# A change to a kernel

A Trainium2 kernel in raw Bass. Each change is traced through the code before it is run; then its result is given, and at the end why.

## The inputs

From the reference program:

~~~python
kernel_name = 'mk_cond_seq_d1_seqx_r4_32abf0'
~~~

The reference program's inputs, by name, type and shape:

~~~text
x: float32 [4, 512, 256]
cond_1024: float32 [4, 256]
L0_cond_W_mod: float32 [256, 1536]
L0_cond_b_mod: float32 [1536]
L0_cond_W_qkv: float32 [256, 3072]
L0_cond_W_out: float32 [1024, 256]
L0_cond_b_out: float32 [256]
L0_cond_W1: float32 [256, 1024]
L0_cond_b1: float32 [1024]
L0_cond_W2: float32 [1024, 256]
L0_cond_b2: float32 [256]
~~~

## The kernel

This version passes the check below.

~~~python
from contextlib import ExitStack
import concourse.bass as bass
from concourse import mybir
F32 = mybir.dt.float32
F16 = mybir.dt.float16
I32 = mybir.dt.int32
ACT = mybir.ActivationFunctionType
ALU = mybir.AluOpType
AX = mybir.AxisListType
P = 128
EPS = 1e-5
WS = 64.0
RSQRT_MAGIC = 1597463007.0
def dit_block_kernel(nc, x, cond, W_mod, b_mod, W_qkv, W_out, b_out, W1, b1, W2, b2, out):
    B, T, D = x.shape
    COND = cond.shape[1]
    INNER = W_out.shape[0]
    MLP = W1.shape[1]
    DH = 64
    PAIRS = INNER // (2 * DH)
    NP = B * PAIRS
    QT = T // P
    KC = T // P
    DC = D // P
    CC = COND // P
    FC = MLP // P
    NT = B * QT
    assert T == 512 and D == 256 and COND == 256 and 2 * DH == P and QT == 4
    x_tiles = x.rearrange("b (t p) d -> p b t d", p=P)
    out_tiles = out.rearrange("b (t p) d -> p b t d", p=P)
    with ExitStack() as ctx:
        def sb(name, shape, dt):
            return ctx.enter_context(nc.sbuf_tensor(name, shape, dt))
        def sem(name):
            return ctx.enter_context(nc.semaphore(name))
        wqkv_hi = sb("wqkv_hi", [P, DC, 3, PAIRS, P], F16)
        wqkv_lo = sb("wqkv_lo", [P, DC, 3, PAIRS, P], F16)
        wout_hi = sb("wout_hi", [P, PAIRS, D], F16)
        wout_lo = sb("wout_lo", [P, PAIRS, D], F16)
        w1_hi = sb("w1_hi", [P, DC, MLP], F16)
        w1_lo = sb("w1_lo", [P, DC, MLP], F16)
        w2_hi = sb("w2_hi", [P, FC, D], F16)
        w2_lo = sb("w2_lo", [P, FC, D], F16)
        bias_rows = sb("bias_rows", [P, 2, D], F16)
        ones = sb("ones", [P, P], F16)
        ident = sb("ident", [P, P], F32)
        gates = sb("gates", [P, B, 2, D], F32)
        modT = sb("modT", [P, 8, B], F32)
        b1_col = sb("b1_col", [P, FC], F32)
        bmod_col = sb("bmod_col", [P, 6 * DC], F32)
        xnT_hi = sb("xnT_hi", [P, DC, B, T], F16)
        xnT_lo = sb("xnT_lo", [P, DC, B, T], F16)
        stats = sb("stats", [P, NT, 6], F32)
        mv = sb("mv", [P, NT, 2], F32)
        var = sb("var", [P, NT], F32)
        rstd = sb("rstd", [P, NT], F32)
        newton = sb("newton", [P, NT], F32)
        cond_sb = sb("cond_sb", [B, COND], F32)
        exp_c = sb("exp_c", [P, CC, B], F32)
        silu_c = sb("silu_c", [P, CC, B], F32)
        wait_bearer = sb("wait_bearer", [P, 1], F32)
        recip = sb("recip", [P, QT, 2], F32)
        one = sb("one", [P, 1], F32)
        neg_max = sb("neg_max", [P, 2, 2], F32)
        sums = sb("sums", [P, 2, QT, 2], F32)
        r1 = sb("r1", [P, 2 * NP * T], F16)
        o_hi = r1[:, 0:NP * T].rearrange("p (b h t) -> p b h t", b=B, h=PAIRS)
        o_lo = r1[:, NP * T:2 * NP * T].rearrange("p (b h t) -> p b h t", b=B, h=PAIRS)
        r1f = r1[:, :].bitcast(F32)
        at = [0]
        def stage(n):
            at[0] += n
            return r1f[:, at[0] - n:at[0]]
        wqkv_raw = stage(DC * 3 * INNER)
        wmod_raw = stage(CC * 6 * D).rearrange("p (c n) -> p c n", c=CC)
        wout_raw = stage(PAIRS * D)
        w1_raw = stage(DC * MLP)
        w2_raw = stage(FC * D)
        r2 = sb("r2", [P, 2 * 2 * 2 * KC * T], F16)
        probsT_hi = r2[:, 0:16 * T].rearrange("p (u h k q) -> p u h k q", u=2, h=2, k=KC)
        probsT_lo = r2[:, 16 * T:32 * T].rearrange("p (u h k q) -> p u h k q", u=2, h=2, k=KC)
        r2f = r2[:, :].bitcast(F32)
        x_all = r2f[:, 0:NT * D].rearrange("p (b t d) -> p b t d", b=B, t=QT)
        mod1 = r2f[:, NT * D:NT * D + 2 * T].rearrange("p (u t) -> p u t", u=2)
        silu_rep = r2f[:, NT * D + 2 * T:NT * D + 2 * T + CC * B * P].rearrange("p (c b m) -> p c b m", c=CC, b=B)
        bmod_rep = r2f[:, NT * D + 4 * T:NT * D + 5 * T].rearrange("p (g d) -> p g d", g=2)
        bias_raw = r2f[:, NT * D + 5 * T:NT * D + 6 * T].rearrange("p (g d) -> p g d", g=2)
        bias_hi = r2[:, 2 * (NT * D + 6 * T):2 * (NT * D + 6 * T) + 2 * D].rearrange("p (g d) -> p g d", g=2)
        h_hi = r2[:, 2 * NT * D:2 * NT * D + FC * T].rearrange("p (f t) -> p f t", f=FC)
        h_lo = r2[:, 2 * NT * D + FC * T:2 * NT * D + 2 * FC * T].rearrange("p (f t) -> p f t", f=FC)
        r3 = sb("r3", [P, 2, 2, T], F32)
        probs = r3
        mod2 = r3[:, 0, :, :]
        gelu_out = r3[:, 1, :, :]
        r4 = sb("r4", [P, 16 * T], F16)
        q2 = r4[:, 0:4 * T].rearrange("p (u h t) -> p u h t", u=2, h=2)
        k2_hi = r4[:, 4 * T:8 * T].rearrange("p (u h t) -> p u h t", u=2, h=2)
        k2_lo = r4[:, 8 * T:12 * T].rearrange("p (u h t) -> p u h t", u=2, h=2)
        q_hi, q_lo, k_hi, k_lo = (r4[:, (12 + i) * T:(13 + i) * T] for i in range(4))
        r4f = r4[:, :].bitcast(F32)
        xn2 = r4f[:, 0:2 * T].rearrange("p (t d) -> p t d", t=QT)
        scaled = r4f[:, 2 * T:4 * T].rearrange("p (h t d) -> p h t d", h=2, t=2)
        xn2T_hi = r4[:, 8 * T:10 * T].rearrange("p (c t) -> p c t", c=DC)
        xn2T_lo = r4[:, 10 * T:12 * T].rearrange("p (c t) -> p c t", c=DC)
        v_hi = sb("v_hi", [P, 2, KC, P], F16)
        v_lo = sb("v_lo", [P, 2, KC, P], F16)
        recip_rep = sb("recip_rep", [P, QT, 2, DH], F32)
        recip_T = sb("recip_T", [P, T], F32)
        o_norm = sb("o_norm", [P, T], F32)
        ps_scores = [ctx.enter_context(nc.psum_tensor(f"ps_scores{i}", [P, 2, T], F32)) for i in range(2)]
        ps_turn = ctx.enter_context(nc.psum_tensor("ps_turn", [P, 2, T], F32))
        ps_proj = ctx.enter_context(nc.psum_tensor("ps_proj", [P, T], F32))
        ps_vals = ctx.enter_context(nc.psum_tensor("ps_vals", [P, T], F32))
        ps_attn = ps_scores[0][:, :, :].rearrange("p k (t d) -> p k t d", t=2)
        ps_mlp = ps_scores[1][:, :, :].rearrange("p k (t d) -> p k t d", t=2)
        ps_hid = [ps_proj, ps_vals]
        cond_loaded = sem("cond_loaded")
        wmod_loaded = sem("wmod_loaded")
        x_loaded = [sem(f"x_loaded{b}") for b in range(B)]
        wqkv_loaded = sem("wqkv_loaded")
        wrest_loaded = sem("wrest_loaded")
        small_loaded = sem("small_loaded")
        consts_ready = sem("consts_ready")
        cond_turned = sem("cond_turned")
        exp_c_ready = sem("exp_c_ready")
        silu_ready = sem("silu_ready")
        mod_made = sem("mod_made")
        modT_ready = sem("modT_ready")
        gates_made = sem("gates_made")
        gates_read = sem("gates_read")
        xn_ready = sem("xn_ready")
        xn_turned = sem("xn_turned")
        mod1_ready = sem("mod1_ready")
        xnT_hi_ready = sem("xnT_hi_ready")
        xnT_lo_ready = sem("xnT_lo_ready")
        wqkv_hi_ready = sem("wqkv_hi_ready")
        wqkv_lo_ready = sem("wqkv_lo_ready")
        wrest_step = sem("wrest_step")
        wrest_ready = sem("wrest_ready")
        bias_hi_ready = sem("bias_hi_ready")
        bias_ready = sem("bias_ready")
        dve_chain = sem("dve_chain")
        k_made, k_hi_ready, k_lo_ready, k_spread = (sem(n) for n in ("k_made", "k_hi_ready", "k_lo_ready", "k_spread"))
        q_made, q_hi_ready, q_lo_ready, q_spread = (sem(n) for n in ("q_made", "q_hi_ready", "q_lo_ready", "q_spread"))
        v_made, v_hi_ready, v_lo_ready = (sem(n) for n in ("v_made", "v_hi_ready", "v_lo_ready"))
        scores_made = sem("scores_made")
        max_ready = sem("max_ready")
        probs_ready = sem("probs_ready")
        turned = sem("turned")
        turn_hi_ready = sem("turn_hi_ready")
        turn_lo_ready = sem("turn_lo_ready")
        vals_made = sem("vals_made")
        recip_ready = sem("recip_ready")
        recip_rep_ready = sem("recip_rep_ready")
        recip_turned = sem("recip_turned")
        recip_T_ready = sem("recip_T_ready")
        o_norm_ready = sem("o_norm_ready")
        o_hi_ready = sem("o_hi_ready")
        o_lo_ready = sem("o_lo_ready")
        xr_loaded = sem("xr_loaded")
        attn_made = sem("attn_made")
        attn_read = sem("attn_read")
        xn2_ready = sem("xn2_ready")
        xn2_turned = sem("xn2_turned")
        mod2_ready = sem("mod2_ready")
        xn2T_hi_ready = sem("xn2T_hi_ready")
        xn2T_lo_ready = sem("xn2T_lo_ready")
        hid_made = sem("hid_made")
        gelu_ready = sem("gelu_ready")
        h_hi_ready = sem("h_hi_ready")
        h_lo_ready = sem("h_lo_ready")
        mlp_made = sem("mlp_made")
        mlp_read = sem("mlp_read")
        y_ready = sem("y_ready")
        stored = sem("stored")
        def over_pairs(eng, pair):
            pair(0, 0)
            pair(1, 1)
            with eng.Fori(1, NP // 2 - 1) as i:
                pair(2 * i, 0)
                pair(2 * i + 1, 1)
            for j in (NP - 2, NP - 1, NP, NP + 1):
                pair(j, j % 2)
        def exists(j, back=0, ahead=0):
            return not isinstance(j, int) or 0 <= j - back + ahead < NP
        def over_batches(eng, body):
            body(0, False, False)
            with eng.Fori(1, B - 1) as b:
                body(b, True, False)
            body(B - 1, True, True)
        block = ctx.enter_context(nc.Block())
        @block.sync
        def _(sp):
            sp.dma_start(cond_sb[:, :], cond).then_inc(cond_loaded, 16)
            sp.dma_start(wmod_raw, W_mod.rearrange("(c p) n -> p c n", p=P)).then_inc(wmod_loaded, 16)
            for b in range(B):
                sp.dma_start(x_all[:, b, :, :], x_tiles[:, b, :, :]).then_inc(x_loaded[b], 16)
            with nc.allow_non_contiguous_dma(reason="bias vectors to columns"):
                sp.dma_start(bmod_col[:, :], b_mod.rearrange("(k p) -> p k", p=P)).then_inc(small_loaded, 16)
                sp.dma_start(b1_col[:, :], b1.rearrange("(k p) -> p k", p=P)).then_inc(small_loaded, 16)
            for g, k in ((0, 2), (1, 5)):
                row = b_mod[k * D:(k + 1) * D].rearrange("(a n) -> a n", a=1)
                sp.dma_start(bmod_rep[:, g, :], row.to_broadcast([P, D])).then_inc(small_loaded, 16)
            for g, b_row in ((0, b_out), (1, b2)):
                for part in (0, 32):
                    sp.dma_start(bias_raw[part:part + 1, g, :], b_row.rearrange("(a n) -> a n", a=1)).then_inc(small_loaded, 16)
            sp.dma_start(wqkv_raw.rearrange("p (c n) -> p c n", c=DC),
                         W_qkv.rearrange("(c p) n -> p c n", p=P)).then_inc(wqkv_loaded, 16)
            sp.dma_start(wout_raw.rearrange("p (c n) -> p c n", c=PAIRS),
                         W_out.rearrange("(c p) n -> p c n", p=P)).then_inc(wrest_loaded, 16)
            sp.dma_start(w1_raw.rearrange("p (c n) -> p c n", c=DC),
                         W1.rearrange("(c p) n -> p c n", p=P)).then_inc(wrest_loaded, 16)
            sp.dma_start(w2_raw.rearrange("p (c n) -> p c n", c=FC),
                         W2.rearrange("(c p) n -> p c n", p=P)).then_inc(wrest_loaded, 16)
            def spread_k(ready, u):
                sp.wait_ge(k_hi_ready, ready)
                sp.wait_ge(k_lo_ready, ready)
                for h in range(2):
                    for half in range(2):
                        for src, dst in ((k_hi, k2_hi), (k_lo, k2_lo)):
                            sp.dma_start(dst[DH * half:DH * (half + 1), u, h, :],
                                         src[DH * h:DH * (h + 1), :]).then_inc(k_spread, 16)
            def spread_q(ready, u):
                sp.wait_ge(q_hi_ready, ready)
                sp.wait_ge(q_lo_ready, ready)
                for h in range(2):
                    for half, src in ((0, q_hi), (1, q_lo)):
                        sp.dma_start(q2[DH * half:DH * (half + 1), u, h, :],
                                     src[DH * h:DH * (h + 1), :]).then_inc(q_spread, 16)
            spread_k(1, 0)
            spread_q(1, 0)
            def pair(j, u):
                if exists(j, ahead=1):
                    spread_k(j + 2, 1 - u)
                    spread_q(j + 2, 1 - u)
            over_pairs(sp, pair)
            sp.wait_ge(vals_made, KC * NP)
            sp.dma_start(x_all, x_tiles).then_inc(xr_loaded, 16)
            def store(b, before, last):
                for half in range(2):
                    sp.wait_ge(y_ready, 2 * b + half + 1)
                    sp.dma_start(out_tiles[:, b, 2 * half:2 * half + 2, :],
                                 x_all[:, b, 2 * half:2 * half + 2, :]).then_inc(stored, 16)
            over_batches(sp, store)
            sp.wait_ge(stored, 16 * 2 * B)
        @block.gpsimd
        def _(pool):
            nc.gpsimd.memset(ident[:, :], 0.0).then_inc(wrest_step, 1)
            nc.gpsimd.memset(ones[:, :], 1.0)
            nc.gpsimd.memset(one[:, :], 1.0)
            nc.gpsimd.memset(bias_rows[:, :, :], 0.0)
            pool.wait_ge(wrest_step, 1)
            nc.gpsimd.affine_select(out=ident[:, :], in_=ident[:, :], compare_op=ALU.not_equal, fill=1.0, base=0,
                                    pattern=[[-1, P]], channel_multiplier=1).then_inc(consts_ready, 1)
            pool.wait_ge(wrest_loaded, 48)
            n = 1
            for raw, hi, lo in ((wout_raw, wout_hi, wout_lo), (w1_raw, w1_hi, w1_lo), (w2_raw, w2_hi, w2_lo)):
                flat_hi = hi[:, :, :].rearrange("p c n -> p (c n)")
                flat_lo = lo[:, :, :].rearrange("p c n -> p (c n)")
                nc.gpsimd.tensor_scalar(raw, raw, WS, None, ALU.mult).then_inc(wrest_step, 1)
                pool.wait_ge(wrest_step, n + 1)
                nc.gpsimd.tensor_copy(flat_hi, raw).then_inc(wrest_step, 1)
                pool.wait_ge(wrest_step, n + 2)
                nc.gpsimd.tensor_tensor(flat_lo, raw, flat_hi, ALU.subtract).then_inc(wrest_ready, 1)
                n += 2
            def pair(j, u):
                if exists(j, back=1):
                    pool.wait_ge(recip_ready, j)
                    if exists(j, back=2):
                        pool.wait_ge(recip_turned, j - 1)
                    nc.gpsimd.tensor_tensor(recip_rep[:, :, :, :].rearrange("p t h d -> p (t h) d"),
                                            recip[:, :, :].rearrange("p t h -> p (t h)").unsqueeze(2).to_broadcast([P, 2 * QT, DH]),
                                            one[:, :].unsqueeze(2).to_broadcast([P, 2 * QT, DH]),
                                            ALU.mult).then_inc(recip_rep_ready, 1)
                if exists(j, back=2):
                    n = j - 2
                    b, h = (n // PAIRS, n % PAIRS)
                    pool.wait_ge(o_norm_ready, j - 1)
                    nc.gpsimd.tensor_copy(o_hi[:, b, h, :], o_norm[:, :]).then_inc(o_hi_ready, 1)
                    pool.wait_ge(o_hi_ready, j - 1)
                    nc.gpsimd.tensor_tensor(o_lo[:, b, h, :], o_norm[:, :], o_hi[:, b, h, :], ALU.subtract).then_inc(o_lo_ready, 1)
            over_pairs(pool, pair)
        @block.scalar
        def _(act):
            act.wait_ge(cond_turned, 1)
            nc.scalar.activation(exp_c[:, :, :], ps_vals[:, 0:CC * B].rearrange("p (c b) -> p c b", c=CC), ACT.Exp,
                                 scale=-1.0).then_inc(exp_c_ready, 1)
            act.wait_ge(wqkv_loaded, 16)
            flat = wqkv_hi[:, :, :, :, :].rearrange("p c w h m -> p (c w h m)")
            part = DC * 3 * INNER // 4
            for i in range(4):
                nc.scalar.activation(flat[:, i * part:(i + 1) * part], wqkv_raw[:, i * part:(i + 1) * part], ACT.Copy,
                                     scale=WS).then_inc(wqkv_hi_ready, 1)
            act.wait_ge(small_loaded, 16 * 8)
            act.wait_ge(consts_ready, 1)
            nc.scalar.activation(bias_rows[0:1, :, :], bias_raw[0:1, :, :], ACT.Copy, scale=WS)
            nc.scalar.activation(bias_hi[32:33, :, :], bias_raw[32:33, :, :], ACT.Copy, scale=WS).then_inc(bias_hi_ready, 1)
            act.wait_ge(modT_ready, 1)
            for b in range(B):
                for c in range(DC):
                    n = b * DC + c
                    act.wait_ge(xn_turned, n + 1)
                    if n >= 2:
                        act.wait_ge(xnT_lo_ready, n - 1)
                    nc.scalar.activation(mod1[:, c, :], ps_turn[:, c, :], ACT.Identity, bias=modT[:, c, b:b + 1],
                                         scale=modT[:, DC + c, b:b + 1]).then_inc(mod1_ready, 1)
                    act.wait_ge(mod1_ready, n + 1)
                    nc.scalar.activation(xnT_hi[:, c, b, :], mod1[:, c, :], ACT.Copy).then_inc(xnT_hi_ready, 1)
            def k_part(n):
                act.wait_ge(k_made, n + 1)
                if exists(n, back=1):
                    act.wait_ge(k_spread, 128 * n)
                nc.scalar.activation(k_hi, ps_proj[:, :], ACT.Copy, scale=DH ** -0.5 / WS).then_inc(k_hi_ready, 1)
            def q_part(n):
                act.wait_ge(q_made, n + 1)
                if exists(n, back=1):
                    act.wait_ge(q_spread, 64 * n)
                nc.scalar.activation(q_hi, ps_proj[:, :], ACT.Copy, scale=1 / WS).then_inc(q_hi_ready, 1)
            def turn_part(s, u, qt, first_of_buffer):
                for h in range(2):
                    act.wait_ge(turned, 2 * s + h + 1)
                    nc.scalar.activation(probsT_hi[:, u, h, :, qt * P:(qt + 1) * P],
                                         ps_turn[:, h, :].rearrange("p (k q) -> p k q", k=KC),
                                         ACT.Copy).then_inc(turn_hi_ready, 1)
            k_part(0)
            q_part(0)
            def pair(j, u):
                for qt in range(QT):
                    s = QT * j + qt
                    back = 1 if qt < 2 else 0
                    if exists(j, back=back):
                        if qt == 2 and exists(j, back=2):
                            act.wait_ge(vals_made, KC * (j - 1))
                        turn_part(s - 2, u if qt >= 2 else 1 - u, (qt + 2) % QT, qt == 2)
                    if exists(j):
                        act.wait_ge(max_ready, s + 1)
                        for h in range(2):
                            e = nc.scalar.activation(probs[:, qt % 2, h, :], ps_scores[qt % 2][:, h, :], ACT.Exp,
                                                     bias=neg_max[:, qt % 2, h:h + 1],
                                                     accum_out=sums[:, u, qt, h:h + 1])
                        e.then_inc(probs_ready, 1)
                    if qt == 0 and exists(j, ahead=1):
                        k_part(j + 1)
                    if qt == 1 and exists(j, ahead=1):
                        q_part(j + 1)
                    if qt == 2 and exists(j, back=1):
                        act.wait_ge(recip_turned, j)
                        if exists(j, back=2):
                            act.wait_ge(o_norm_ready, j - 1)
                        nc.scalar.activation(recip_T[:, :], ps_proj[:, :], ACT.Copy).then_inc(recip_T_ready, 1)
                    if qt == 3 and exists(j):
                        act.wait_ge(v_made, j + 1)
                        if exists(j, back=2):
                            act.wait_ge(vals_made, KC * (j - 1))
                        nc.scalar.activation(v_hi[:, u, :, :], ps_proj[:, :].rearrange("p (k m) -> p k m", k=KC), ACT.Copy,
                                             scale=1 / WS).then_inc(v_hi_ready, 1)
            over_pairs(act, pair)
            def batch(b, before, last):
                for c in range(DC):
                    act.wait_ge(xn2_turned, DC * b + c + 1)
                    if before:
                        act.wait_ge(xn2T_lo_ready, DC * b)
                    nc.scalar.activation(mod2[:, c, :], ps_turn[:, c, :], ACT.Identity, bias=modT[:, 4 + c, bass.ds(b, 1)],
                                         scale=modT[:, 4 + DC + c, bass.ds(b, 1)]).then_inc(mod2_ready, 1)
                    act.wait_ge(mod2_ready, DC * b + c + 1)
                    if before:
                        act.wait_ge(hid_made, FC * b)
                    nc.scalar.activation(xn2T_hi[:, c, :], mod2[:, c, :], ACT.Copy).then_inc(xn2T_hi_ready, 1)
                for f in range(FC):
                    act.wait_ge(hid_made, FC * b + f + 1)
                    if f >= 2:
                        act.wait_ge(h_lo_ready, FC * b + f - 1)
                    elif before:
                        act.wait_ge(h_lo_ready, FC * b)
                    nc.scalar.activation(gelu_out[:, f % 2, :], ps_hid[f % 2][:, :], ACT.Gelu, bias=b1_col[:, f:f + 1],
                                         scale=1 / WS).then_inc(gelu_ready, 1)
                    act.wait_ge(gelu_ready, FC * b + f + 1)
                    if f == 0:
                        if before:
                            act.wait_ge(mlp_made, 2 * b)
                    nc.scalar.activation(h_hi[:, f, :], gelu_out[:, f % 2, :], ACT.Copy).then_inc(h_hi_ready, 1)
            over_batches(act, batch)
        @block.vector
        def _(dve):
            count = [0]
            def link(ins, base=0):
                count[0] += 1
                ins.then_inc(dve_chain, 1)
                dve.wait_ge(dve_chain, base + count[0])
            def rsqrt(v, y, t, base=0):
                link(nc.vector.tensor_scalar(y.bitcast(I32), v.bitcast(I32), -0.5, RSQRT_MAGIC, ALU.mult, ALU.add), base)
                for _ in range(3):
                    link(nc.vector.tensor_tensor(t, y, y, ALU.mult), base)
                    link(nc.vector.scalar_tensor_tensor(out=t, in0=t, scalar=-0.5, in1=v, op0=ALU.mult, op1=ALU.mult), base)
                    link(nc.vector.scalar_tensor_tensor(out=y, in0=t, scalar=1.5, in1=y, op0=ALU.add, op1=ALU.mult), base)
            dve.wait_ge(exp_c_ready, 1)
            link(nc.vector.tensor_scalar(exp_c[:, :, :], exp_c[:, :, :], 1.0, None, ALU.add))
            link(nc.vector.reciprocal(exp_c[:, :, :], exp_c[:, :, :]))
            link(nc.vector.tensor_tensor(silu_c[:, :, :], exp_c[:, :, :],
                                         ps_vals[:, 0:CC * B].rearrange("p (c b) -> p c b", c=CC), ALU.mult))
            nc.vector.tensor_copy(silu_rep, silu_c[:, :, :].unsqueeze(3).to_broadcast([P, CC, B, P])).then_inc(silu_ready, 1)
            for b in range(B):
                dve.wait_ge(x_loaded[b], 16)
                for t in range(QT):
                    ins = nc.vector.bn_stats(stats[:, b * QT + t, :], x_all[:, b, t, :])
            link(ins)
            for t in range(NT):
                ins = nc.vector.bn_aggr(mv[:, t, :], stats[:, t, :])
            link(ins)
            link(nc.vector.tensor_scalar(var[:, :], mv[:, :, 1], EPS, None, ALU.add))
            rsqrt(var[:, :], rstd[:, :], newton[:, :])
            for b in range(B):
                for t in range(QT):
                    n = b * QT + t
                    ins = nc.vector.tensor_scalar(x_all[:, b, t, :], x_all[:, b, t, :], mv[:, n, 0:1], rstd[:, n:n + 1],
                                                  ALU.subtract, ALU.mult)
                ins.then_inc(xn_ready, 1)
            dve.wait_ge(small_loaded, 16 * 8)
            dve.wait_ge(mod_made, 1)
            made = ps_proj[:, 0:8 * B].rearrange("p (k b) -> p k b", b=B)
            for g in range(2):
                ins = nc.vector.tensor_tensor(modT[:, 4 * g:4 * g + 4, :], made[:, 4 * g:4 * g + 4, :],
                                              bmod_col[:, 6 * g:6 * g + 4].unsqueeze(2).to_broadcast([P, 4, B]), ALU.add)
            link(ins)
            for g in range(2):
                ins = nc.vector.tensor_scalar(modT[:, 4 * g + 2:4 * g + 4, :], modT[:, 4 * g + 2:4 * g + 4, :], 1.0, None, ALU.add)
            ins.then_inc(modT_ready, 1)
            dve.wait_ge(gates_made, 1)
            for b in range(B):
                ins = nc.vector.tensor_tensor(gates[:, b, :, :], ps_scores[b // 2][:, b % 2, :].rearrange("p (g d) -> p g d", g=2),
                                              bmod_rep, ALU.add)
            ins.then_inc(gates_read, 1)
            dve.wait_ge(gates_read, 1)
            nc.vector.tensor_scalar(gates[:, :, :, :], gates[:, :, :, :], 1 / WS, None, ALU.mult)
            flat_hi = wqkv_hi[:, :, :, :, :].rearrange("p c w h m -> p (c w h m)")
            flat_lo = wqkv_lo[:, :, :, :, :].rearrange("p c w h m -> p (c w h m)")
            part = DC * 3 * INNER // 4
            for i in range(4):
                dve.wait_ge(wqkv_hi_ready, i + 1)
                sl = slice(i * part, (i + 1) * part)
                nc.vector.scalar_tensor_tensor(out=flat_lo[:, sl], in0=wqkv_raw[:, sl], scalar=WS, in1=flat_hi[:, sl],
                                               op0=ALU.mult, op1=ALU.subtract).then_inc(wqkv_lo_ready, 1)
            dve.wait_ge(bias_hi_ready, 1)
            nc.vector.scalar_tensor_tensor(out=bias_rows[32:33, :, :], in0=bias_raw[32:33, :, :], scalar=WS,
                                           in1=bias_hi[32:33, :, :], op0=ALU.mult, op1=ALU.subtract).then_inc(bias_ready, 1)
            for b in range(B):
                for c in range(DC):
                    dve.wait_ge(xnT_hi_ready, b * DC + c + 1)
                    nc.vector.tensor_tensor(xnT_lo[:, c, b, :], mod1[:, c, :], xnT_hi[:, c, b, :],
                                            ALU.subtract).then_inc(xnT_lo_ready, 1)
            def lo_of(out, ps, scale, hi, done):
                nc.vector.scalar_tensor_tensor(out=out, in0=ps, scalar=scale, in1=hi, op0=ALU.mult,
                                               op1=ALU.subtract).then_inc(done, 1)
            def k_part(n):
                dve.wait_ge(k_hi_ready, n + 1)
                lo_of(k_lo, ps_proj[:, :], DH ** -0.5 / WS, k_hi, k_lo_ready)
            def q_part(n):
                dve.wait_ge(q_hi_ready, n + 1)
                lo_of(q_lo, ps_proj[:, :], 1 / WS, q_hi, q_lo_ready)
            k_part(0)
            q_part(0)
            def pair(j, u):
                for qt in range(QT):
                    s = QT * j + qt
                    if qt == 2 and exists(j, back=2):
                        dve.wait_ge(vals_made, KC * (j - 1))
                        dve.wait_ge(recip_T_ready, j - 1)
                        if exists(j, back=3):
                            dve.wait_ge(o_lo_ready, j - 2)
                        nc.vector.tensor_tensor(o_norm[:, :], ps_vals[:, :], recip_T[:, :], ALU.mult).then_inc(o_norm_ready, 1)
                    if exists(j):
                        dve.wait_ge(scores_made, s + 1)
                        nc.vector.tensor_reduce(neg_max[:, qt % 2, :], ps_scores[qt % 2][:, :, :], AX.X, ALU.max,
                                                negate=True).then_inc(max_ready, 1)
                    if exists(j, back=1 if qt < 2 else 0):
                        tu, tq = (u if qt >= 2 else 1 - u), (qt + 2) % QT
                        for h in range(2):
                            dve.wait_ge(turn_hi_ready, 2 * (s - 2) + h + 1)
                            nc.vector.tensor_tensor(probsT_lo[:, tu, h, :, tq * P:(tq + 1) * P],
                                                    ps_turn[:, h, :].rearrange("p (k q) -> p k q", k=KC),
                                                    probsT_hi[:, tu, h, :, tq * P:(tq + 1) * P],
                                                    ALU.subtract).then_inc(turn_lo_ready, 1)
                    if qt == 0 and exists(j, ahead=1):
                        k_part(j + 1)
                    if qt == 1 and exists(j, ahead=1):
                        q_part(j + 1)
                    if qt == 1 and exists(j, back=1):
                        dve.wait_ge(probs_ready, QT * j)
                        if exists(j, back=2):
                            dve.wait_ge(recip_rep_ready, j - 1)
                        nc.vector.reciprocal(recip[:, :, :], sums[:, 1 - u, :, :]).then_inc(recip_ready, 1)
                    if qt == 3 and exists(j):
                        dve.wait_ge(v_hi_ready, j + 1)
                        lo_of(v_lo[:, u, :, :], ps_proj[:, :].rearrange("p (k m) -> p k m", k=KC), 1 / WS, v_hi[:, u, :, :],
                              v_lo_ready)
            over_pairs(dve, pair)
            dve.wait_ge(xr_loaded, 16)
            LINKS = 2 + 1 + 1 + 1 + 10
            start = count[0]
            def batch(b, before, last):
                count[0] = start
                base = LINKS * b
                g_rows = [gates[:, b, g, :].unsqueeze(1).to_broadcast([P, 2, D]) for g in range(2)]
                if before:
                    dve.wait_ge(y_ready, 2 * b)
                for half in range(2):
                    dve.wait_ge(attn_made, 2 * b + half + 1)
                    ins = nc.vector.tensor_tensor(scaled[:, half, :, :], ps_attn[:, half, :, :], g_rows[0], ALU.mult)
                    ins.then_inc(attn_read, 1)
                dve.wait_ge(attn_read, 2 * b + 2)
                for half in range(2):
                    rows = x_all[:, b, 2 * half:2 * half + 2, :]
                    link(nc.vector.tensor_tensor(rows, rows, scaled[:, half, :, :], ALU.add), base)
                nc.vector.memset(wait_bearer[:, :], 0.0)
                for t in range(QT):
                    ins = nc.vector.bn_stats(stats[:, t, :], x_all[:, b, t, :])
                link(ins, base)
                nc.vector.memset(wait_bearer[:, :], 0.0)
                for t in range(QT):
                    ins = nc.vector.bn_aggr(mv[:, t, :], stats[:, t, :])
                link(ins, base)
                link(nc.vector.tensor_scalar(var[:, 0:QT], mv[:, 0:QT, 1], EPS, None, ALU.add), base)
                rsqrt(var[:, 0:QT], rstd[:, 0:QT], newton[:, 0:QT], base)
                if before:
                    dve.wait_ge(xn2_turned, DC * b)
                for t in range(QT):
                    ins = nc.vector.tensor_scalar(xn2[:, t, :], x_all[:, b, t, :], mv[:, t, 0:1], rstd[:, t:t + 1],
                                                  ALU.subtract, ALU.mult)
                ins.then_inc(xn2_ready, 1)
                for c in range(DC):
                    dve.wait_ge(xn2T_hi_ready, DC * b + c + 1)
                    nc.vector.tensor_tensor(xn2T_lo[:, c, :], mod2[:, c, :], xn2T_hi[:, c, :],
                                            ALU.subtract).then_inc(xn2T_lo_ready, 1)
                for f in range(FC):
                    dve.wait_ge(h_hi_ready, FC * b + f + 1)
                    nc.vector.tensor_tensor(h_lo[:, f, :], gelu_out[:, f % 2, :], h_hi[:, f, :],
                                            ALU.subtract).then_inc(h_lo_ready, 1)
                for half in range(2):
                    rows = x_all[:, b, 2 * half:2 * half + 2, :]
                    dve.wait_ge(mlp_made, 2 * b + half + 1)
                    nc.vector.tensor_tensor(scaled[:, half, :, :], ps_mlp[:, half, :, :], g_rows[1],
                                            ALU.mult).then_inc(mlp_read, 1)
                    dve.wait_ge(mlp_read, 2 * b + half + 1)
                    ins = nc.vector.tensor_tensor(rows, rows, scaled[:, half, :, :], ALU.add)
                    ins.then_inc(y_ready, 1)
                assert count[0] - start == LINKS
            over_batches(dve, batch)
        @block.tensor
        def _(pe):
            def split_product(out, w_hi, w_lo, m_hi, m_lo, first, last):
                nc.tensor.matmul(out, w_hi, m_hi, start=first, stop=False)
                nc.tensor.matmul(out, w_hi, m_lo, start=False, stop=False)
                return nc.tensor.matmul(out, w_lo, m_hi, start=False, stop=last)
            pe.wait_ge(cond_loaded, 16)
            pe.wait_ge(consts_ready, 1)
            for c in range(CC):
                ins = nc.tensor.transpose(ps_vals[:, c * B:(c + 1) * B], cond_sb[:, c * P:(c + 1) * P], ident[0:B, 0:B])
            ins.then_inc(cond_turned, 1)
            pe.wait_ge(silu_ready, 1)
            pe.wait_ge(wmod_loaded, 16)
            for g in range(2):
                for k in range(4):
                    col = (6 * g + k) * P
                    for c in range(CC):
                        ins = nc.tensor.matmul(ps_proj[:, (4 * g + k) * B:(4 * g + k + 1) * B],
                                               wmod_raw[:, c, col:col + P], silu_c[:, c, :],
                                               start=(c == 0), stop=(c == CC - 1))
            ins.then_inc(mod_made, 1)
            for b in range(B):
                for g, k in ((0, 2), (1, 5)):
                    for c in range(CC):
                        ins = nc.tensor.matmul(ps_scores[b // 2][:, b % 2, g * D:(g + 1) * D], silu_rep[:, c, b, :],
                                               wmod_raw[:, c, k * D:(k + 1) * D], start=(c == 0), stop=(c == CC - 1))
            ins.then_inc(gates_made, 1)
            for b in range(B):
                pe.wait_ge(xn_ready, b + 1)
                for c in range(DC):
                    n = b * DC + c
                    if n >= 2:
                        pe.wait_ge(mod1_ready, n - 1)
                    for t in range(QT):
                        ins = nc.tensor.transpose(ps_turn[:, c, t * P:(t + 1) * P], x_all[:, b, t, c * P:(c + 1) * P], ident[:, :])
                    ins.then_inc(xn_turned, 1)
            def head_slices(n):
                return n // PAIRS, n % PAIRS
            def project(which, n, done):
                b, h = head_slices(n)
                for c in range(DC):
                    ins = split_product(ps_proj[:, :], wqkv_hi[:, c, which, h, :], wqkv_lo[:, c, which, h, :],
                                        xnT_hi[:, c, b, :], xnT_lo[:, c, b, :], c == 0, c == DC - 1)
                ins.then_inc(done, 1)
            def project_v(n, done):
                b, h = head_slices(n)
                for k in range(KC):
                    sl = slice(k * P, (k + 1) * P)
                    for c in range(DC):
                        ins = split_product(ps_proj[:, sl], xnT_hi[:, c, b, sl], xnT_lo[:, c, b, sl],
                                            wqkv_hi[:, c, 2, h, :], wqkv_lo[:, c, 2, h, :], c == 0, c == DC - 1)
                ins.then_inc(done, 1)
            def values(k, u):
                for i, (v, p) in enumerate(((v_hi, probsT_hi), (v_hi, probsT_lo), (v_lo, probsT_hi))):
                    for h in range(2):
                        ins = nc.tensor.matmul(ps_vals[DH * h:DH * (h + 1), :], v[:, u, k, DH * h:DH * (h + 1)],
                                               p[:, u, h, k, :], start=(k == 0 and i == 0), stop=(k == KC - 1 and i == 2))
                ins.then_inc(vals_made, 1)
            pe.wait_ge(xnT_lo_ready, B * DC)
            pe.wait_ge(wqkv_lo_ready, 4)
            pe.wait_ge(gates_read, 1)
            project(1, 0, k_made)
            pe.wait_ge(k_lo_ready, 1)
            project(0, 0, q_made)
            def pair(j, u):
                for qt in range(QT):
                    s = QT * j + qt
                    if exists(j):
                        if qt == 0:
                            pe.wait_ge(k_spread, 128 * (j + 1))
                            pe.wait_ge(q_spread, 64 * (j + 1))
                        if qt >= 2 or exists(j, back=1):
                            pe.wait_ge(probs_ready, s - 1)
                        for h in range(2):
                            for k2 in (k2_hi, k2_lo):
                                ins = nc.tensor.matmul(ps_scores[qt % 2][:, h, :], q2[:, u, h, qt * P:(qt + 1) * P],
                                                       k2[:, u, h, :], start=(k2 is k2_hi), stop=(k2 is k2_lo))
                        ins.then_inc(scores_made, 1)
                    if exists(j, back=1 if qt < 2 else 0):
                        pe.wait_ge(probs_ready, s - 1)
                        for h in range(2):
                            if qt != 2 or exists(j, back=1):
                                pe.wait_ge(turn_lo_ready, 2 * (s - 3) + h + 1)
                            for k in range(KC):
                                ins = nc.tensor.transpose(ps_turn[:, h, k * P:(k + 1) * P],
                                                          probs[:, qt % 2, h, k * P:(k + 1) * P], ident[:, :])
                            ins.then_inc(turned, 1)
                    if qt == 0:
                        if exists(j, ahead=1):
                            if exists(j, back=1):
                                pe.wait_ge(v_lo_ready, j)
                            else:
                                pe.wait_ge(q_lo_ready, 1)
                            project(1, j + 1, k_made)
                        if exists(j, back=2):
                            values(2, u)
                    if qt == 1:
                        if exists(j, ahead=1):
                            pe.wait_ge(k_lo_ready, j + 2)
                            project(0, j + 1, q_made)
                        if exists(j, back=2):
                            values(3, u)
                    if qt == 2 and exists(j, back=1):
                        pe.wait_ge(turn_lo_ready, 2 * QT * j)
                        pe.wait_ge(v_lo_ready, j)
                        if exists(j, back=2):
                            pe.wait_ge(o_norm_ready, j - 1)
                        values(0, 1 - u)
                        pe.wait_ge(recip_rep_ready, j)
                        pe.wait_ge(q_lo_ready, (j if isinstance(j, int) and j >= NP - 1 else j + 1) + 1 if exists(j, ahead=1) else NP)
                        if not exists(j):
                            pe.wait_ge(v_lo_ready, NP)
                        for t in range(QT):
                            ins = nc.tensor.transpose(ps_proj[:, t * P:(t + 1) * P],
                                                      recip_rep[:, t, :, :].rearrange("p h d -> p (h d)"), ident[:, :])
                        ins.then_inc(recip_turned, 1)
                    if qt == 3:
                        if exists(j):
                            if exists(j, back=1):
                                pe.wait_ge(recip_T_ready, j)
                            elif exists(j, ahead=1):
                                pe.wait_ge(q_lo_ready, j + 2)
                            project_v(j, v_made)
                        if exists(j, back=1):
                            values(1, 1 - u)
            over_pairs(pe, pair)
            def attn_out(b):
                pe.wait_ge(o_lo_ready, PAIRS * (b + 1))
                for half in range(2):
                    if not isinstance(b, int) or b > 0:
                        pe.wait_ge(attn_read, 2 * b)
                    for t in range(2):
                        tok = slice((2 * half + t) * P, (2 * half + t + 1) * P)
                        o = ps_attn[:, half, t, :]
                        nc.tensor.matmul(o, ones[:, :], bias_rows[:, 0, :], start=True, stop=False)
                        for h in range(PAIRS):
                            ins = split_product(o, o_hi[:, b, h, tok], o_lo[:, b, h, tok], wout_hi[:, h, :], wout_lo[:, h, :],
                                                False, h == PAIRS - 1)
                    ins.then_inc(attn_made, 1)
            pe.wait_ge(recip_T_ready, NP)
            pe.wait_ge(o_norm_ready, NP)
            pe.wait_ge(wrest_ready, 3)
            pe.wait_ge(bias_ready, 1)
            attn_out(0)
            def batch(b, before, last):
                pe.wait_ge(xn2_ready, b + 1)
                for c in range(DC):
                    if before:
                        pe.wait_ge(mod2_ready, DC * b)
                    for t in range(QT):
                        ins = nc.tensor.transpose(ps_turn[:, c, t * P:(t + 1) * P], xn2[:, t, c * P:(c + 1) * P], ident[:, :])
                    ins.then_inc(xn2_turned, 1)
                pe.wait_ge(xn2T_lo_ready, DC * (b + 1))
                for f in range(FC):
                    if f >= 2:
                        pe.wait_ge(gelu_ready, FC * b + f - 1)
                    elif before:
                        pe.wait_ge(gelu_ready, FC * b)
                    for c in range(DC):
                        sl = slice(f * P, (f + 1) * P)
                        ins = split_product(ps_hid[f % 2][:, :], w1_hi[:, c, sl], w1_lo[:, c, sl], xn2T_hi[:, c, :],
                                            xn2T_lo[:, c, :], c == 0, c == DC - 1)
                    ins.then_inc(hid_made, 1)
                if not last:
                    attn_out(b + 1)
                pe.wait_ge(h_lo_ready, FC * (b + 1))
                if before:
                    pe.wait_ge(mlp_read, 2 * b)
                for half in range(2):
                    for t in range(2):
                        tok = slice((2 * half + t) * P, (2 * half + t + 1) * P)
                        o = ps_mlp[:, half, t, :]
                        nc.tensor.matmul(o, ones[:, :], bias_rows[:, 1, :], start=True, stop=False)
                        for f in range(FC):
                            ins = split_product(o, h_hi[:, f, tok], h_lo[:, f, tok], w2_hi[:, f, :], w2_lo[:, f, :],
                                                False, f == FC - 1)
                    ins.then_inc(mlp_made, 1)
            over_batches(pe, batch)
_INS = ['x', 'cond_1024', 'L0_cond_W_mod', 'L0_cond_b_mod', 'L0_cond_W_qkv', 'L0_cond_W_out', 'L0_cond_b_out',
        'L0_cond_W1', 'L0_cond_b1', 'L0_cond_W2', 'L0_cond_b2']
_OUTS = [((4, 512, 256), 'float32')]
def kernel(**inputs):
    import numpy as _np
    import concourse.bacc as _bacc
    from concourse import mybir as _mybir
    from concourse.bass_utils import run_bass_kernel_spmd as _run
    nc = _bacc.Bacc("TRN2", target_bir_lowering=False, num_devices=1)
    arrays, args = {}, []
    for name in _INS:
        a = _np.ascontiguousarray(inputs[name])
        arrays[f"in_{name}_dram"] = a
        args.append(nc.dram_tensor(f"in_{name}_dram", a.shape, _mybir.dt.from_np(a.dtype), kind="ExternalInput").ap())
    for i, (shape, dtype) in enumerate(_OUTS):
        dt = _mybir.dt.from_np(_np.dtype(dtype))
        args.append(nc.dram_tensor(f"out_{i}_dram", shape, dt, kind="ExternalOutput").ap())
    dit_block_kernel(nc, *args)
    r = _run(nc, [arrays], core_ids=[0])
    got = tuple(r.results[0][f"out_{i}_dram"] for i in range(len(_OUTS)))
    return got[0]
~~~

## The check

Each version is built for the chip and then run in the instruction-level simulator with its race detector on. The run must end, and the outputs must be finite and agree with the reference within bounds. A version can fail by a data race, a semaphore race, a deadlock, NaN or inf, wrong values, a read of memory that it has not written, or a refusal by the build. The simulator fills memory that was never written with NaN and refuses most reads of bytes that still belong to an earlier tile. The race detector takes semaphore waits and drains, with what follows from them, as order. Queue order serves between TensorE's matmuls and transposes, except in the row-tile case below; on another engine it does not order a compute instruction's write after an earlier compute instruction's read, whatever the distance. It also counts as data races, when nothing orders them, two engines on one PSUM bank and 32-partition quadrant, reads included; two matmuls from different row tiles of one tiling mode into one bank and quadrant; and two Pool instructions in which different Q7 cores both read or both write the same 16 partitions, the cores being counted from each operand's start partition. A wait on an engine's compute instruction covers its earlier compute instructions. Most reads of SBUF or PSUM bytes last written under another tensor's name are refused, padding included.

## Change 1, to the kernel above

~~~diff
--- before.py
+++ after.py
@@ -466,7 +466,10 @@
                         dve.wait_ge(vals_made, KC * (j - 1))
                         dve.wait_ge(recip_T_ready, j - 1)
                         if exists(j, back=3):
-                            dve.wait_ge(o_lo_ready, j - 2)
+                            if exists(j, back=1):
+                                dve.wait_ge(recip_rep_ready, j)
+                            else:
+                                dve.wait_ge(o_lo_ready, j - 2)
                         nc.vector.tensor_tensor(o_norm[:, :], ps_vals[:, :], recip_T[:, :], ALU.mult).then_inc(o_norm_ready, 1)
                     if exists(j):
                         dve.wait_ge(scores_made, s + 1)
~~~

### Trace

1. One hunk, in the vector engine's `pair`, ahead of the write of `o_norm` at `qt == 2`. The wait `o_lo_ready >= j - 2` becomes `recip_rep_ready >= j` where pair j-1 exists, and stays in the else branch. It touches `o_norm`, `o_lo_ready` and `recip_rep_ready`. No buffer, shape, operand or instruction is added.

2. Trips. The output shape gives B = 4. NP = 4·PAIRS stays symbolic here. For a register j, `exists` is always true, so in the loop the new wait applies from j = 2. For the integer trips, NP-2, NP-1 and NP take the new wait (j-1 < NP). At j = NP+1, `exists(j, back=1)` is false and the old wait `o_lo_ready >= NP-1` stays.

3. What the old wait guarded. The vector engine at trip j writes `o_norm` for pair j-2, which brings `o_norm_ready` to j-1. Pool at trip j waits `o_norm_ready >= j - 1`, reads `o_norm` in `tensor_copy(o_hi...)`, and reads it again in `tensor_tensor(o_lo...)`, which brings `o_lo_ready` to j-1. The next write, at trip j+1, waited `o_lo_ready >= j-1`. So the write at vector trip j must follow both Pool reads of Pool trip j-1.

4. Counting `recip_rep_ready`. Pool increments it once per trip with `exists(j, back=1)`, so for j = 1..NP, and Pool trip j brings it to j. In Pool program order, trip j-1 ends with the `o_hi` copy and the `o_lo` subtraction, and trip j then begins with the `recip_rep` instruction.

5. Does `recip_rep_ready >= j` cover Pool's reads of trip j-1? The wait is on a later Pool compute instruction, and the check states that a wait on an engine's compute instruction covers its earlier compute instructions.
 - j = 2: no earlier read exists.
 - j = 3: value 3 comes from Pool trip 3, issued after the `o_lo` subtraction of trip 2 (pair 0), the last read.
 - j = 10, where NP allows it: value 10 follows the reads of trip 9.
 - j = NP: value NP follows the reads of trip NP-1.
 - j = NP+1: the old wait needs NP-1, made at Pool trip NP.

6. Do the Q7 cores undo that cover? The Trainium skill (GPSIMD Engine Reference) warns that consecutive Pool instructions are no barrier between cores. It also says an instruction completes only when all eight cores are done, and that each core starts the next instruction after finishing its share of the previous one. All operands here span partitions 0..127, so core k handles the same 16 partitions in both instructions. Completion of `recip_rep` by all cores thus follows each core's read of `o_norm`.

7. Can the new wait deadlock? Pool trip j needs three things before it increments:
 - `recip_ready >= j`: the vector engine's reciprocal at trip j, `qt == 1`, which precedes the `qt == 2` wait in program order.
 - `recip_turned >= j - 1`: TensorE trip j-1, `qt == 2`. That needs `turn_lo_ready >= 8(j-1)`, reached by the vector engine at trip j-1, qt 1. It also needs `v_lo_ready >= j-1` (trip j-2), `o_norm_ready >= j-2` (trip j-1), `recip_rep_ready >= j-1`, and `q_lo_ready >= j+1` at most (trip j-1, qt 1).
 - The end of Pool trip j-1: `o_norm_ready >= j-2`, again from vector trip j-1.
 Every one lies before the blocked point, so there is no cycle. At j = 2 the concrete needs are `recip_ready >= 2` and `recip_turned >= 1`, both produced earlier.

8. Can different increments meet the wait? `recip_rep_ready` has one producer instruction on one engine, +1 per trip, never cleared. Increment j+1 needs `recip_ready >= j+1`, which the vector engine makes at trip j+1, after this wait. At the wait the value is therefore at most j, and only increment j satisfies it.

9. Does `o_lo_ready` lose anything else? TensorE still waits `o_lo_ready >= PAIRS * (b + 1)` in `attn_out` before reading `o_hi` and `o_lo`. The old vector wait ordered later vector work after Pool trip j-1. The new wait sits later in Pool's stream, so it implies at least as much. The expression `j` is a register value that the loop already uses in waits, and `exists` resolves at trace time.

10. Weighing. The riskiest access is the vector write of `o_norm` over Pool's read in the `o_lo` subtraction of the previous trip. `dve.wait_ge(recip_rep_ready, j)` closes it through the later Pool instruction, and the kept `o_lo_ready` wait closes it at j = NP+1. No cycle or ambiguous count turned up, and the arithmetic is unchanged. The version is expected to pass.

Verdict before the run: it passes the check (chance of passing: 90 in 100).

### Result

The version passed the check.

## Why change 1 passed

A near version deadlocked:

~~~text
DeadlockException: Deadlock detected!
simulate(): machine quiescent with 17 timeline(s) still parked — deadlock:
  core 0 I-1395: parked on SemWait { wait: SyncWait { sync_type: semaphore, id: 148, ant_name: Some("recip_rep_ready"), wait_mode: sem_ge_imm, wait_value: Some(33), wait_reg: None }, receive_overhead_ns: 7 }
  core 0 I-182: parked on SemWait { wait: SyncWait { sync_type: semaphore, id: 168, ant_name: Some("y_ready"), wait_mode: sem_ge_imm, wait_value: Some(1), wait_reg: None }, receive_overhead_ns: 0 }
[cut]
~~~

From that version to this one:

~~~diff
--- before.py
+++ after.py
@@ -467,5 +467,8 @@
                         dve.wait_ge(recip_T_ready, j - 1)
                         if exists(j, back=3):
-                            dve.wait_ge(recip_rep_ready, j)
+                            if exists(j, back=1):
+                                dve.wait_ge(recip_rep_ready, j)
+                            else:
+                                dve.wait_ge(o_lo_ready, j - 2)
                         nc.vector.tensor_tensor(o_norm[:, :], ps_vals[:, :], recip_T[:, :], ALU.mult).then_inc(o_norm_ready, 1)
                     if exists(j):
~~~

Two places could have broken. The first is VectorE's write of `o_norm` at trip j over Pool's reads at trip j-1, the last being the `o_lo` subtraction. `dve.wait_ge(recip_rep_ready, j)` waits on the next Pool instruction, and by the check's rule a wait on an engine's compute instruction covers its earlier compute instructions.

The second is the last trip. From the code, Pool increments `recip_rep_ready` only under `exists(j, back=1)`, at j = 1..NP, so it ends at NP. `over_pairs` runs on to j = NP+1, where `exists(j, back=3)` still holds. The near version waits there for NP+1.

Its message shows I-1395 parked on `recip_rep_ready` with `wait_value` 33. That fits NP = 32, as only this wait asks for NP+1: TensorE's wait on that semaphore sits under `exists(j, back=1)` and asks at most NP, and VectorE's other wait on it, at `qt == 1`, asks at most NP-1. I-182 waits for `y_ready` 1, likely the first `store`, which a stuck VectorE never releases.

The hunk's inner `exists(j, back=1)` sends that trip to `dve.wait_ge(o_lo_ready, j - 2)`, value 31. Pool makes it at trip 32 after `o_norm_ready >= 31`, which VectorE gave at trip 32. The pass is the simulator's; the chip was not run.

The trace in hindsight. Steps 2, 4 and 5 decided it: `recip_rep_ready` ends at NP, it covers Pool's earlier reads, and the else branch takes j = NP+1. The trace never stated that a wait for NP+1 could not be met, which the near version's deadlock shows. NP stayed symbolic; the value 33 implies NP = 32, so the j = 10 trip of step 5 exists. The pass settles steps 7 and 8 for the simulator. Step 6's argument about the Q7 cores on the chip was not run.

To carry over. When a wait in a pipelined loop is moved to another semaphore, count that semaphore's final value from the `exists` guard of its producer and compare it with the value asked on each epilogue trip. Then check that the new producer stands after the guarded reads in its engine's program order.
